# A change to a kernel

A Trainium2 kernel in Tile for eight cores. Each change is traced through the code before it is run; then its result is given, and at the end why.

## The reference

~~~python
import numpy as np
import jax
import jax.numpy as jnp
def _softmax(x, axis=-1):
    return jax.nn.softmax(x, axis=axis)
def _gelu(x):
    return jax.nn.gelu(x, approximate=True)
def _silu(x):
    return jax.nn.silu(x)
def _sigmoid(x):
    return jax.nn.sigmoid(x)
def _layernorm(x, axis=-1, eps=1e-05):
    m = jnp.mean(x, axis=axis, keepdims=True)
    v = jnp.var(x, axis=axis, keepdims=True)
    return (x - m) / jnp.sqrt(v + eps)
def _scatter_add(tgt, idx, src, axis=0):
    return tgt.at[idx].add(src)
def _segment_sum(src, seg, n):
    return jax.ops.segment_sum(src, seg, n)
kernel_name = 'mk_flamingo_gated_d1_seqx_r4_1dc17b'
def setup_float32(seed: int=0):
    np.random.seed(seed)
    _w = jnp.asarray
    def _rec_inputs():
        import jax
        import jax.numpy as jnp
        _rk = jax.random.key(0)
        x = -0.0002928 + 1 * jax.random.normal(jax.random.fold_in(_rk, 1), (4, 1024, 256), jnp.float32)
        _lenS = 1024 - jax.random.randint(jax.random.fold_in(_rk, 7), (4,), 0, max(1, 1024 // 4) + 1, jnp.int32)
        _lenS2 = 77 - jax.random.randint(jax.random.fold_in(_rk, 8), (4,), 0, max(1, 77 // 4) + 1, jnp.int32)
        _ctx_1024P = jax.random.normal(jax.random.fold_in(_rk, 11), (4, 16, 256), jnp.float32)
        _ctx_1024c = jax.random.dirichlet(jax.random.fold_in(_rk, 511), 0.3 * jnp.ones((16,), jnp.float32), (4, 77))
        _ctx_1024t = jnp.einsum('bsk,bkd->bsd', _ctx_1024c, _ctx_1024P)
        _ctx_1024t = _ctx_1024t * jax.lax.rsqrt(jnp.mean(jnp.square(_ctx_1024t)) + 1e-12) * 0.953939
        ctx_1024 = -1.39393e-06 + 0.999914 * (_ctx_1024t + 0.3 * jax.random.normal(jax.random.fold_in(_rk, 611), (4, 77, 256), jnp.float32))
        _g = jax.random.normal(jax.random.fold_in(_rk, 9001), (2, 1), jnp.float32)
        _g = jnp.sign(_g) * jnp.maximum(jnp.abs(_g), 1.0) + (_g == 0) * 1.0
        g_xattn = _g[0]
        g_ffn = _g[1]
        return (x, ctx_1024, g_xattn, g_ffn)
    x, ctx_1024, g_xattn, g_ffn = _rec_inputs()
    def _L0_xattn_setup():
        import jax, jax.numpy as jnp
        import numpy as np
        import math
        HEADS = 16
        D_MODEL = 256
        D_K = D_MODEL // HEADS
        key = jax.random.key(0)
        ks = jax.random.split(key, 11)
        B, S = (2, 512)
        s = 1.0 / math.sqrt(D_MODEL)
        return {'q': jax.random.normal(ks[0], (B, S, D_MODEL), jnp.float32), 'k': jax.random.normal(ks[1], (B, S, D_MODEL), jnp.float32), 'v': jax.random.normal(ks[2], (B, S, D_MODEL), jnp.float32), 'Wq': jax.random.normal(ks[3], (D_MODEL, D_MODEL), jnp.float32) * s, 'bq': jax.random.normal(ks[4], (D_MODEL,), jnp.float32) * s, 'Wk': jax.random.normal(ks[5], (D_MODEL, D_MODEL), jnp.float32) * s, 'bk': jax.random.normal(ks[6], (D_MODEL,), jnp.float32) * s, 'Wv': jax.random.normal(ks[7], (D_MODEL, D_MODEL), jnp.float32) * s, 'bv': jax.random.normal(ks[8], (D_MODEL,), jnp.float32) * s, 'Wo': jax.random.normal(ks[9], (D_MODEL, D_MODEL), jnp.float32) * s, 'bo': jax.random.normal(ks[10], (D_MODEL,), jnp.float32) * s}
    _L0_xattn_all = _L0_xattn_setup()
    _L0_xattn_in = {k: v for k, v in _L0_xattn_all.items() if k in ('Wq', 'bq', 'Wk', 'bk', 'Wv', 'bv', 'Wo', 'bo')}
    del _L0_xattn_all
    def _L0_ffn_setup():
        import jax, jax.numpy as jnp
        import numpy as np
        EMBED_DIM = 256
        HIDDEN_DIM = 1024
        NUM_EXPERTS = 8
        TOP_K = 2
        key = jax.random.key(0)
        ks = jax.random.split(key, 4)
        std1 = float(np.sqrt(2.0 / EMBED_DIM))
        std2 = float(np.sqrt(2.0 / HIDDEN_DIM))
        x = jax.random.normal(ks[0], (1, 512, EMBED_DIM), dtype=jnp.float32)
        w_router = jax.random.normal(ks[1], (EMBED_DIM, NUM_EXPERTS), dtype=jnp.float32) * 0.02
        w1 = jax.random.normal(ks[2], (NUM_EXPERTS, EMBED_DIM, HIDDEN_DIM), dtype=jnp.float32) * std1
        b1 = jnp.zeros((NUM_EXPERTS, HIDDEN_DIM), dtype=jnp.float32)
        w2 = jax.random.normal(ks[3], (NUM_EXPERTS, HIDDEN_DIM, EMBED_DIM), dtype=jnp.float32) * std2
        b2 = jnp.zeros((NUM_EXPERTS, EMBED_DIM), dtype=jnp.float32)
        return {'x': x, 'w_router': w_router, 'w1': w1, 'b1': b1, 'w2': w2, 'b2': b2}
    _L0_ffn_all = _L0_ffn_setup()
    _L0_ffn_in = {k: v for k, v in _L0_ffn_all.items() if k in ('w_router', 'w1', 'b1', 'w2', 'b2')}
    del _L0_ffn_all
    return {'x': x, 'ctx_1024': ctx_1024, 'g_xattn': g_xattn, 'g_ffn': g_ffn, 'L0_xattn_Wq': _L0_xattn_in['Wq'], 'L0_xattn_bq': _L0_xattn_in['bq'], 'L0_xattn_Wk': _L0_xattn_in['Wk'], 'L0_xattn_bk': _L0_xattn_in['bk'], 'L0_xattn_Wv': _L0_xattn_in['Wv'], 'L0_xattn_bv': _L0_xattn_in['bv'], 'L0_xattn_Wo': _L0_xattn_in['Wo'], 'L0_xattn_bo': _L0_xattn_in['bo'], 'L0_ffn_w_router': _L0_ffn_in['w_router'], 'L0_ffn_w1': _L0_ffn_in['w1'], 'L0_ffn_b1': _L0_ffn_in['b1'], 'L0_ffn_w2': _L0_ffn_in['w2'], 'L0_ffn_b2': _L0_ffn_in['b2']}
def reference_float32(x, ctx_1024, g_xattn, g_ffn, L0_xattn_Wq, L0_xattn_bq, L0_xattn_Wk, L0_xattn_bk, L0_xattn_Wv, L0_xattn_bv, L0_xattn_Wo, L0_xattn_bo, L0_ffn_w_router, L0_ffn_w1, L0_ffn_b1, L0_ffn_w2, L0_ffn_b2):
    import jax
    import jax.numpy as jnp
    def _L0_xattn_ref(q, k, v, Wq, bq, Wk, bk, Wv, bv, Wo, bo):
        import jax, jax.numpy as jnp
        import numpy as np
        import math
        HEADS = 16
        D_MODEL = 256
        D_K = D_MODEL // HEADS
        B, S, _ = q.shape
        def proj(x, W, b):
            y = x @ W.T + b
            return y.reshape(B, -1, HEADS, D_K).transpose(0, 2, 1, 3)
        qh, kh, vh = (proj(q, Wq, bq), proj(k, Wk, bk), proj(v, Wv, bv))
        scores = jnp.abs(jnp.einsum('bhsd,bhtd->bhst', qh, kh) / math.sqrt(D_K))
        attn = jax.nn.softmax(scores, axis=-1)
        out = jnp.einsum('bhst,bhtd->bhsd', attn, vh)
        concat = out.transpose(0, 2, 1, 3).reshape(B, S, D_MODEL)
        return concat @ Wo.T + bo
    def _L0_ffn_ref(x, w_router, w1, b1, w2, b2):
        import jax, jax.numpy as jnp
        import numpy as np
        EMBED_DIM = 256
        HIDDEN_DIM = 1024
        NUM_EXPERTS = 8
        TOP_K = 2
        orig_shape = x.shape
        xf = x.reshape(-1, EMBED_DIM)
        logits = xf @ w_router
        probs = jax.nn.softmax(logits, axis=-1)
        topk_w, topk_idx = jax.lax.top_k(probs, TOP_K)
        mask = jax.nn.one_hot(topk_idx, NUM_EXPERTS, dtype=xf.dtype)
        weights = jnp.sum(topk_w[..., None] * mask, axis=1)
        h = jnp.einsum('te,ieh->tih', xf, w1) + b1
        h = jax.nn.gelu(h)
        out = jnp.einsum('tih,ihe->tie', h, w2) + b2
        out = jnp.sum(out * weights[..., None], axis=1)
        return out.reshape(orig_shape)
    x = x + jnp.tanh(g_xattn[0]) * _L0_xattn_ref(_layernorm(x, axis=-1), ctx_1024, ctx_1024, L0_xattn_Wq, L0_xattn_bq, L0_xattn_Wk, L0_xattn_bk, L0_xattn_Wv, L0_xattn_bv, L0_xattn_Wo, L0_xattn_bo)
    x = x + jnp.tanh(g_ffn[0]) * _L0_ffn_ref(_layernorm(x, axis=-1), L0_ffn_w_router, L0_ffn_w1, L0_ffn_b1, L0_ffn_w2, L0_ffn_b2)
    return x
_drawn_inputs = setup_float32
def setup_float32(seed=0):
    import zlib
    import numpy as np
    out = dict(_drawn_inputs(seed))
    spreads = {'L0_ffn_b1': (0.0, 0.376), 'L0_ffn_b2': (0.0, 0.384)}
    factors = {}
    for name, (base, spread) in spreads.items():
        noise = np.random.default_rng([zlib.crc32(name.encode()), seed]).standard_normal(out[name].shape)
        drawn = base * np.exp(spread * noise) if base else spread * noise
        out[name] = jnp.asarray(drawn.astype(out[name].dtype))
    for name, factor in factors.items():
        out[name] = (out[name] * factor).astype(out[name].dtype)
    return out
def setup_inputs():
    return {k: jnp.asarray(v).astype(jnp.bfloat16) for k, v in setup_float32(0).items()}
def reference(**inputs):
    out = reference_float32(**{k: v.astype(jnp.float32) for k, v in inputs.items()})
    return jax.tree.map(lambda v: v.astype(jnp.bfloat16), out)
~~~

## The kernel

This version passes the check below.

~~~python
import numpy as np
import ml_dtypes
from concourse import mybir, bass
from concourse.libnrt import PhysicalAddress, get_dma_mask_from_physical, logical_to_physical_core_id
F32 = mybir.dt.float32
BF = mybir.dt.bfloat16
I32 = mybir.dt.int32
U32 = mybir.dt.uint32
AF = mybir.ActivationFunctionType
ALU = mybir.AluOpType
AX = mybir.AxisListType
NG = 2
TT = 2
G = 256
CAP = 256
R = 5
def input_shard_spec():
    return {
        "x": (("core_a", "core_b"), "hbm", None),
        "ctx_1024": (("core_a", "core_b"), None, None),
    }
def _consts():
    ident = np.eye(128, dtype=np.float32)
    iota1 = np.tile(np.arange(1, 257, dtype=np.float32), (128, 1))
    tri = np.triu(np.ones((128, 128), np.float32), 1)
    ones = np.ones((128, 128), np.float32)
    mk = (np.arange(128)[:, None] // 16 == np.arange(8)[None, :]).astype(np.float32)
    r = np.arange(640)
    head = np.where(r < 616, r // 77, -1)
    mv = (head[:, None] == np.arange(128)[None, :] // 16).astype(np.float32)
    md = (head[:, None] == np.arange(8)[None, :]).astype(np.float32)
    mvo = np.concatenate([mv, md], 1).reshape(5, 128, 136).transpose(1, 0, 2).reshape(128, 680)
    i8 = np.tile(np.arange(8, dtype=np.float32), (128, 1))
    rest = np.concatenate([iota1, tri, ones, mvo, i8], 1)
    return np.concatenate([ident, mk], 1).astype(ml_dtypes.bfloat16), rest.astype(ml_dtypes.bfloat16)
def kernel(tc, ins, outs):
    nc = tc.nc
    V = nc.vector
    S = nc.scalar
    T = nc.tensor
    PL = nc.gpsimd
    out = outs[0]
    ET = mybir.EngineType
    id_np, rest_np = _consts()
    id_d = nc.inline_tensor(id_np, "k_ident")
    rest_d = nc.inline_tensor(rest_np, "k_rest")
    CW = rest_np.shape[1]
    with (
        tc.sbuf_pool(name="sb", bufs=1) as sb,
        tc.sbuf_pool(name="rot", bufs=2) as rot,
        tc.sbuf_pool(name="rot3", bufs=4) as rot3,
        tc.sbuf_pool(name="fb", bufs=1) as fb,
        tc.psum_pool(name="ps", bufs=1) as ps,
        tc.manual_schedule(engines={ET.PE, ET.Activation, ET.DVE}),
    ):
        banks = [ps.tile([128, 512], F32, name=f"bk{i}") for i in range(8)]
        use = {"list": list(range(8)), "i": 0}
        def phase(lst):
            use["list"], use["i"] = lst, 0
        def view(b, shape, dt):
            n = int(np.prod(shape[1:]))
            ap = banks[b][:] if dt == F32 else banks[b][:].bitcast(dt)
            ap = ap[:, 0:n]
            return ap.rearrange("p (a b) -> p a b", a=shape[1]) if len(shape) == 3 else ap
        def pb(shape, dt):
            b = use["list"][use["i"] % len(use["list"])]
            use["i"] += 1
            return view(b, shape, dt)
        zb = sb.tile([128, 512], BF, name="zb")
        V.memset(zb[:], 0.0)
        mhalf = sb.tile([128, TT], F32, name="mhalf")
        V.memset(mhalf[:], -0.5)
        def busy(n):
            for _ in range(n):
                T.matmul(banks[7][:], lhsT=zb[:, 0:128], rhs=zb[:], start=True, stop=True)
        busy(7)
        x_sb = sb.tile([128, 4, 256], BF, name="x_sb")
        xv = ins["x"][:, :, :].flatten().rearrange("(p t f) -> p t f", p=128, t=4)
        wnat = {}
        for nm in ("Wk", "Wq", "Wv", "Wo"):
            wnat[nm] = sb.tile([128, 2, 256], BF, name=f"{nm}_nat")
        def ldw(nm, eng):
            eng.dma_start(out=wnat[nm][:], in_=ins[f"L0_xattn_{nm}"][:, :].rearrange("(a p) f -> p a f", p=128))
        brow = sb.tile([8, 128], BF, name="brow")
        brow_src = {}
        def ldb(i, eng):
            nm = ("bq", "bk", "bv", "bo")[i]
            eng.dma_start(out=brow[2 * i : 2 * i + 2, :], in_=ins[f"L0_xattn_{nm}"][:].rearrange("(a p) -> a p", a=2))
        c1_sb = sb.tile([128, 136], BF, name="c1_sb")
        ctx_sb = sb.tile([77, 256], BF, name="ctx_sb")
        c_sb = sb.tile([128, CW], BF, name="c_sb")
        g_b = sb.tile([128, 2], BF, name="g_b")
        bo_b = sb.tile([128, 256], BF, name="bo_b")
        wr = sb.tile([128, 2, 8], BF, name="wr")
        nc.scalar.dma_start(out=c1_sb[:], in_=id_d[:, :])
        nc.sync.dma_start(out=x_sb[:, 0:2, :], in_=xv[:, 0:2, :])
        ldb(1, PL)
        nc.scalar.dma_start(out=ctx_sb[:], in_=ins["ctx_1024"][0, :, :])
        ldw("Wk", nc.sync)
        ldb(0, PL)
        ldw("Wq", nc.sync)
        ldb(2, PL)
        ldb(3, PL)
        nc.sync.dma_start(out=x_sb[:, 2:4, :], in_=xv[:, 2:4, :])
        ldw("Wv", nc.sync)
        nc.sync.dma_start(out=c_sb[:], in_=rest_d[:, :])
        PL.dma_start(out=g_b[:, 0:1], in_=ins["g_xattn"][:].partition_broadcast(128))
        PL.dma_start(out=g_b[:, 1:2], in_=ins["g_ffn"][:].partition_broadcast(128))
        ldw("Wo", nc.sync)
        nc.sync.dma_start(out=wr[:], in_=ins["L0_ffn_w_router"][:, :].rearrange("(a p) f -> p a f", p=128))
        nc.sync.dma_start(out=bo_b[:], in_=ins["L0_xattn_bo"][:].partition_broadcast(128))
        warm = sb.tile([128, 2], F32, name="warm")
        S.activation(warm[:], zb[:, 0:2], AF.Exp)
        ident = c1_sb[:, 0:128]
        mk = c1_sb[:, 128:136]
        kblk = sb.tile([128, 2, 640], BF, name="kblk")
        ctxr = sb.tile([128, 2, 640], BF, name="ctxr")
        b1p = sb.tile([128, 1024], BF, name="b1p")
        b2p = sb.tile([128, 256], BF, name="b2p")
        PL.memset(ctxr[:, :, 616:640], 0.0)
        PL.memset(kblk[:, :, 616:640], 0.0)
        PL.memset(b1p[:], 0.0)
        PL.memset(b2p[:], 0.0)
        nc.sync.dma_start(out=b1p[0:8, :], in_=ins["L0_ffn_b1"][:, :])
        nc.sync.dma_start(out=b2p[0:8, :], in_=ins["L0_ffn_b2"][:, :])
        w1a = sb.tile([128, 8, 2, 1024], BF, name="w1a")
        w2a = sb.tile([128, 8, 8, 256], BF, name="w2a")
        w1 = [w1a[:, e] for e in range(8)]
        w2 = [w2a[:, e] for e in range(8)]
        for e in range(8):
            nc.sync.dma_start(out=w1[e], in_=ins["L0_ffn_w1"][e, :, :].rearrange("(a p) f -> p a f", p=128))
            nc.sync.dma_start(out=w2[e], in_=ins["L0_ffn_w2"][e, :, :].rearrange("(a p) f -> p a f", p=128))
        o = 0
        iota1 = c_sb[:, o : o + 256]; o += 256
        tri = c_sb[:, o : o + 128]; o += 128
        ones = c_sb[:, o : o + 128]; o += 128
        mvo = c_sb[:, o : o + 680].rearrange("p (r f) -> p r f", r=5); o += 680
        iota8 = c_sb[:, o : o + 8]; o += 8
        xg = [sb.tile([128, 2, CAP], BF, name=f"xg{i}") for i in range(2)]
        hT = [sb.tile([128, 8, CAP], BF, name=f"hT{i}") for i in range(2)]
        oT = [sb.tile([128, 2, CAP], BF, name=f"oT{i}") for i in range(2)]
        every = sb.tile([128, 8, 1024], BF, name="every")
        def fills():
            for tl in oT:
                PL.memset(tl[:], 0.0)
        wT = {nm: sb.tile([128, 2, 256], BF, name=f"{nm}T") for nm in ("Wk", "Wv", "Wq", "Wo")}
        def wtrans(nm, eng=None):
            pt = pb([128, 2, 256], BF)
            for k in range(2):
                for a in range(2):
                    T.transpose(pt[:, k, a * 128 : (a + 1) * 128], wnat[nm][:, a, k * 128 : (k + 1) * 128], ident)
            (V.tensor_copy if eng is V else S.copy)(wT[nm][:], pt[:])
        x1 = sb.tile([128, 4, 256], F32, name="x1")
        xp = sb.tile([128, 4, 256], F32, name="xp")
        xn2b = sb.tile([128, 4, 256], BF, name="xn2b")
        P = sb.tile([128, 4, 8, CAP], BF, name="P")
        fin = sb.tile([128, 4, 256], BF, name="fin")
        cnt = sb.tile([1, NG, 17], I32, name="cnt")
        shift = sb.tile([128, 1], F32, name="shift")
        V.memset(shift[:], -64.0)
        c256 = sb.tile([128, 1], BF, name="c256")
        V.memset(c256[:], 256.0)
        st = {}
        gl = sb.tile([128, 1], BF, name="gl")
        gf = sb.tile([128, 2], F32, name="gf")
        tgx = gf[:, 0:1]
        tgf = gf[:, 1:2]
        bf32 = sb.tile([128, 8], F32, name="bf32")
        bcol = sb.tile([128, 8], BF, name="bcol")
        vo = sb.tile([128, 2, R, 136], BF, name="vo")
        def prep_g1():
            V.tensor_scalar(gf[:], g_b[:], 40.0, None, ALU.min)
            S.activation(gf[:], gf[:], AF.Exp, scale=2.0)
        def prep_g2():
            V.tensor_scalar(gf[:], gf[:], 1.0, None, ALU.add)
            V.reciprocal(gf[:], gf[:])
            V.tensor_scalar(gf[:], gf[:], -2.0, 1.0, ALU.mult, ALU.add)
        kept = {}
        def per_group(g, shape, dt, name):
            if (g, name) not in kept:
                kept[g, name] = sb.tile(shape, dt, name=f"{name}{g}")
            return kept[g, name]
        def rstd_pool(var, tag, g):
            y = per_group(g, [128, TT], F32, f"y{tag}")
            V.tensor_scalar(y[:], var, 1e-5, None, ALU.add)
            PL.tensor_tensor(y[:], y[:], mhalf[:], ALU.pow)
            return y
        def prep_ctx():
            pt = pb([128, 2, 128], BF)
            for k in range(2):
                T.transpose(pt[:, k, 0:77], ctx_sb[:, k * 128 : (k + 1) * 128], ident[0:77, 0:77])
            for k in range(2):
                V.tensor_copy(
                    ctxr[:, k, 0:616].rearrange("p (h t) -> p h t", h=8),
                    pt[:, k, 0:77].unsqueeze(1).to_broadcast([128, 8, 77]),
                )
        def prep_bias():
            pt = pb([128, 8], BF)
            T.transpose(pt[:], brow[:], ident[0:8, 0:8])
            S.copy(bf32[:], pt[:])
            S.copy(bcol[:], pt[:])
        def prep_k():
            kps = pb([128, 2, 128], F32)
            for a in range(2):
                for k in range(2):
                    T.matmul(kps[:, a, 0:77], lhsT=wT["Wk"][:, k, a * 128 : (a + 1) * 128], rhs=ctxr[:, k, 0:77], start=(k == 0), stop=(k == 1))
            st["kps"] = kps
        def prep_kb(a):
            V.scalar_tensor_tensor(
                kblk[:, a, 0:616].rearrange("p (h t) -> p h t", h=8),
                st["kps"][:, a, 0:77].unsqueeze(1).to_broadcast([128, 8, 77]),
                bf32[:, 2 + a : 3 + a],
                mk.unsqueeze(2).to_broadcast([128, 8, 77]),
                ALU.add, ALU.mult,
            )
        def prep_v_mm(a):
            for p, (r0, rn) in enumerate(((0, 4), (4, 1))):
                vps = pb([128, 4, 128], F32)
                for r in range(r0, r0 + rn):
                    for k in range(2):
                        T.matmul(vps[:, r - r0, :], lhsT=ctxr[:, k, r * 128 : (r + 1) * 128], rhs=wT["Wv"][:, k, a * 128 : (a + 1) * 128], start=(k == 0), stop=(k == 1))
                st["vps", a, p] = vps
        def prep_v_ev(a):
            for p, (r0, rn) in enumerate(((0, 4), (4, 1))):
                V.tensor_tensor(vo[:, a, r0 : r0 + rn, 0:128], st["vps", a, p][:, 0:rn, :], mvo[:, r0 : r0 + rn, 0:128], ALU.mult)
        b1c = sb.tile([128, 8, 8], F32, name="b1c")
        def prep_b1():
            pt = pb([128, 8, 128], BF)
            for m in range(8):
                T.transpose(pt[:, m, :], b1p[:, m * 128 : (m + 1) * 128], ident)
            S.copy(b1c[:], pt[:, :, 0:8])
        def prep_c():
            cps = pb([128, 256], F32)
            for k in range(2):
                T.matmul(cps[:], lhsT=bcol[:, 4 + k : 5 + k].to_broadcast([128, 128]), rhs=wT["Wo"][:, k, :], start=(k == 0), stop=(k == 1))
            crow = sb.tile([128, 256], F32, name="crow")
            V.tensor_tensor(crow[:], cps[:], bo_b[:], ALU.add)
            PL.tensor_scalar(crow[:], crow[:], tgx, None, ALU.mult)
            for t in range(4):
                PL.tensor_tensor(xp[:, t, :], crow[:], x_sb[:, t, :], ALU.add)
        worh = sb.tile([128, 2, 8], BF, name="worh")
        worl = sb.tile([128, 2, 8], BF, name="worl")
        swr = sb.tile([128, 8], F32, name="swr")
        cwr = sb.tile([128, 8], F32, name="cwr")
        def prep_r1():
            rps = pb([128, 4, 8], F32)
            for j in range(2):
                for k in range(2):
                    T.matmul(rps[:, j, :], lhsT=wnat["Wo"][:, k, j * 128 : (j + 1) * 128], rhs=wr[:, k, :], start=(k == 0), stop=(k == 1))
            worf = sb.tile([128, 2, 8], F32, name="worf")
            V.tensor_scalar(worf[:], rps[:, 0:2, :], tgx, None, ALU.mult)
            V.tensor_copy(worh[:], worf[:])
            V.tensor_tensor(worl[:], worf[:], worh[:], ALU.subtract)
        def prep_r2():
            rps2 = pb([128, 3, 8], F32)
            for k in range(2):
                T.matmul(rps2[:, 0, :], lhsT=ones, rhs=wr[:, k, :], start=(k == 0), stop=(k == 1))
            for k in range(2):
                T.matmul(rps2[:, 1, :], lhsT=bcol[:, 6 + k : 7 + k].to_broadcast([128, 128]), rhs=wr[:, k, :], start=(k == 0), stop=(k == 1))
            for k in range(2):
                for i, w in enumerate((worh, worl)):
                    T.matmul(rps2[:, 2, :], lhsT=bcol[:, 4 + k : 5 + k].to_broadcast([128, 128]), rhs=w[:, k, :], start=(k == 0 and i == 0), stop=(k == 1 and i == 1))
            cw0 = sb.tile([128, 8], F32, name="cw0")
            V.tensor_copy(swr[:], rps2[:, 0, :])
            V.tensor_copy(cw0[:], rps2[:, 1, :])
            V.scalar_tensor_tensor(cwr[:], cw0[:], tgx, rps2[:, 2, :], ALU.mult, ALU.add)
        def a_ln(g):
            t0 = g * TT
            stt = rot.tile([128, TT, 6], F32, name="st")
            mv = rot.tile([128, TT, 2], F32, name="mv")
            for t in range(TT):
                V.bn_stats(stt[:, t, :], x_sb[:, t0 + t, :])
            for t in range(TT):
                V.bn_aggr(mv[:, t, :], stt[:, t, :])
            st["mv", g] = mv
            st["rs", g] = rstd_pool(mv[:, :, 1], "a", g)
        def a_xn(g):
            t0 = g * TT
            mv, rs = st["mv", g], st["rs", g]
            xn = rot.tile([128, TT, 256], BF, name="xn")
            for t in range(TT):
                V.tensor_scalar(xn[:, t, :], x_sb[:, t0 + t, :], mv[:, t, 0:1], rs[:, t : t + 1], ALU.subtract, ALU.mult)
            st["xn", g] = xn
        def a_xnT(g):
            xn = st["xn", g]
            xnT = rot.tile([128, 2, G], BF, name="xnT")
            pt = pb([128, 2, G], BF)
            for t in range(TT):
                for k in range(2):
                    T.transpose(pt[:, k, t * 128 : (t + 1) * 128], xn[:, t, k * 128 : (k + 1) * 128], ident)
            V.tensor_copy(xnT[:], pt[:])
            st["xnT", g] = xnT
        def a_q(g):
            xnT = st["xnT", g]
            qps = pb([128, 2, G], F32)
            for a in range(2):
                for k in range(2):
                    T.matmul(qps[:, a, :], lhsT=wT["Wq"][:, k, a * 128 : (a + 1) * 128], rhs=xnT[:, k, :], start=(k == 0), stop=(k == 1))
            st["qps", g] = qps
            st["qT", g] = rot.tile([128, 2, G], BF, name="qT")
            st["E", g] = rot.tile([128, 10, G], BF, name="E")
        def a_qe(g, a, eng):
            if eng is V:
                V.tensor_scalar(st["qT", g][:, a, :], st["qps", g][:, a, :], bf32[:, a : a + 1], None, ALU.add)
            else:
                S.activation(st["qT", g][:, a, :], st["qps", g][:, a, :], AF.Identity, bias=bf32[:, a : a + 1])
        def a_s(g, j):
            qT = st["qT", g]
            sp = pb([128, 2, G], F32)
            for i in range(2):
                a, r = divmod(2 * j + i, 5)
                T.matmul(sp[:, i, :], lhsT=kblk[:, a, r * 128 : (r + 1) * 128], rhs=qT[:, a, :], start=True, stop=True)
            st["sp", g, j] = sp
        def a_abs(g, j, eng):
            ab = rot3.tile([128, 2, G], F32, name="ab")
            sp = st["sp", g, j]
            if eng is S:
                S.activation(ab[:], sp[:], AF.Abs)
            else:
                V.tensor_scalar(ab[:].bitcast(I32), sp[:].bitcast(I32), 0x7FFFFFFF, None, ALU.bitwise_and)
            st["ab", g, j] = ab
        def a_exp(g, j):
            S.activation(st["E", g][:, 2 * j : 2 * j + 2, :], st["ab", g, j][:], AF.Exp, scale=0.25, bias=shift[:])
        def a_xT(g, eng):
            t0 = g * TT
            xT = rot.tile([128, 2, G], BF, name="xT")
            pt = pb([128, 2, G], BF)
            for k in range(2):
                for t in range(TT):
                    T.transpose(pt[:, k, t * 128 : (t + 1) * 128], x_sb[:, t0 + t, k * 128 : (k + 1) * 128], ident)
            (V.tensor_copy if eng is V else S.copy)(xT[:], pt[:])
            st["xT", g] = xT
        def a_av(g, t):
            E = st["E", g]
            av = pb([128, 2, 136], F32)
            for a in range(2):
                for r in range(R):
                    T.matmul(av[:, a, :], lhsT=E[:, a * 5 + r, t * 128 : (t + 1) * 128], rhs=vo[:, a, r, :], start=(r == 0), stop=(r == 4))
            st["av", g, t] = av
            if t == 0:
                st["at", g] = rot.tile([128, TT, 256], BF, name="at")
        def a_norm(g, t):
            av = st["av", g, t]
            if t == 0:
                st["rd", g] = rot.tile([128, TT, 2, 8], F32, name="rd")
            rd = st["rd", g][:, t]
            V.reciprocal(rd, av[:, :, 128:136])
            V.tensor_tensor(
                st["at", g][:, t, :].rearrange("p (a h d) -> p a h d", a=2, h=8),
                av[:, :, 0:128].rearrange("p a (h d) -> p a h d", h=8),
                rd.unsqueeze(3).to_broadcast([128, 2, 8, 16]),
                ALU.mult,
            )
        def a_ok(g):
            fl = per_group(g, [128, TT * 16], BF, "fl")
            V.tensor_scalar(fl[:], st["rd", g][:].rearrange("p t a h -> p (t a h)"), 1e-30, 0.0, ALU.is_ge, ALU.is_equal)
            st["fl", g] = fl
        def a_atT(g, eng):
            at = st["at", g]
            atT = per_group(g, [128, 2, G], BF, "atT")
            pt = pb([128, 2, G], BF)
            for t in range(TT):
                for k in range(2):
                    T.transpose(pt[:, k, t * 128 : (t + 1) * 128], at[:, t, k * 128 : (k + 1) * 128], ident)
            (V.tensor_copy if eng is V else S.copy)(atT[:], pt[:])
            st["atT", g] = atT
        def a_o(g):
            xT, atT = st["xT", g], st["atT", g]
            op = pb([128, TT, 256], F32)
            for t in range(TT):
                for k in range(2):
                    T.matmul(op[:, t, :], lhsT=atT[:, k, t * 128 : (t + 1) * 128], rhs=wT["Wo"][:, k, :], start=(k == 0), stop=(k == 1))
            st["op", g] = op
            lp = pb([128, TT, 8], F32)
            for t in range(TT):
                ts = slice(t * 128, (t + 1) * 128)
                mm = [(xT, wr), (atT, worh), (atT, worl)]
                for i, (l_, r_) in enumerate(mm):
                    for k in range(2):
                        T.matmul(lp[:, t, :], lhsT=l_[:, k, ts], rhs=r_[:, k, :], start=(i == 0 and k == 0), stop=(i == 2 and k == 1))
            st["lp", g] = lp
        def a_x1(g):
            t0 = g * TT
            V.scalar_tensor_tensor(x1[:, t0 : t0 + TT, :], st["op", g][:], tgx, xp[:, t0 : t0 + TT, :], ALU.mult, ALU.add)
        def a_u(g):
            u = per_group(g, [128, TT, 8], F32, "u")
            V.tensor_tensor(u[:], st["lp", g][:], cwr[:].unsqueeze(1).to_broadcast([128, TT, 8]), ALU.add)
            st["u", g] = u
        def a_ln2(g):
            t0 = g * TT
            st2 = per_group(g, [128, TT, 6], F32, "st2")
            mv2 = per_group(g, [128, TT, 2], F32, "mv2")
            for t in range(TT):
                V.bn_stats(st2[:, t, :], x1[:, t0 + t, :])
            for t in range(TT):
                V.bn_aggr(mv2[:, t, :], st2[:, t, :])
            st["mv2", g] = mv2
            st["rs2", g] = rstd_pool(mv2[:, :, 1], "b", g)
            nm2 = per_group(g, [128, TT], F32, "nm2")
            V.tensor_scalar(nm2[:], mv2[:, :, 0], -1.0, None, ALU.mult)
            st["nm2", g] = nm2
        def a_top2(g):
            u, nm2 = st["u", g], st["nm2", g]
            m8 = per_group(g, [128, TT, 8], F32, "m8")
            i8 = per_group(g, [128, TT, 8], U32, "i8")
            for t in range(TT):
                V.scalar_tensor_tensor(u[:, t, :], swr[:], nm2[:, t : t + 1], u[:, t, :], ALU.mult, ALU.add)
            for t in range(TT):
                V.max(m8[:, t, :], u[:, t, :])
            for t in range(TT):
                V.max_index(i8[:, t, :], m8[:, t, :], u[:, t, :])
            mask = per_group(g, [128, TT, 8], BF, "mask")
            m12 = per_group(g, [128, TT, 2, 8], BF, "m12")
            V.tensor_tensor(m12[:], iota8.unsqueeze(1).unsqueeze(1).to_broadcast([128, TT, 2, 8]), i8[:, :, 0:2].unsqueeze(3).to_broadcast([128, TT, 2, 8]), ALU.is_equal)
            V.tensor_tensor(mask[:], m12[:, :, 0, :], m12[:, :, 1, :], ALU.add)
            st["m12", g] = m12
            st["m8", g] = m8
            st["mask", g] = mask
        def a_pos_mm(g):
            pp = pb([128, 7, 8], F32)
            T.matmul(pp[0:1, 3:7, :].rearrange("p a b -> p (a b)"), lhsT=c256[:], rhs=st["fl", g][:], start=True, stop=True)
            m12 = st["m12", g]
            for w, terms in ((2, ((ones, 0), (ones, 1))), (1, ((ones, 0), (tri, 1))), (0, ((tri, 0),))):
                mm = [(l_, m12[:, t, c, :]) for l_, t in terms for c in range(2)]
                for i, (l_, r_) in enumerate(mm):
                    T.matmul(pp[:, w, :], lhsT=l_, rhs=r_, start=(i == 0), stop=(i == len(mm) - 1))
            st["pp", g] = pp
        def a_nmr(g):
            nmr = per_group(g, [128, TT], F32, "nmr")
            V.tensor_tensor(nmr[:], st["nm2", g][:], st["rs2", g][:], ALU.mult)
            st["nmr", g] = nmr
        def a_xn2(g, t, eng):
            t0 = g * TT
            mv2, rs2 = st["mv2", g], st["rs2", g]
            if eng is S:
                S.activation(xn2b[:, t0 + t, :], x1[:, t0 + t, :], AF.Identity, bias=st["nmr", g][:, t : t + 1], scale=rs2[:, t : t + 1])
            else:
                V.tensor_scalar(xn2b[:, t0 + t, :], x1[:, t0 + t, :], mv2[:, t, 0:1], rs2[:, t : t + 1], ALU.subtract, ALU.mult)
        def a_pos(g):
            pp = st["pp", g]
            V.tensor_scalar(cnt[0:1, g, 0:8], pp[0:1, TT, :], 1.0, None, ALU.max)
            V.tensor_scalar(cnt[0:1, g, 9:17], pp[0:1, TT, :], 128.0, None, ALU.max)
            V.tensor_reduce(cnt[0:1, g, 8:9], pp[0:1, 2:7, :].rearrange("p a b -> p (a b)"), AX.X, ALU.max)
            pos = per_group(g, [128, TT, 8], F32, "pos")
            V.scalar_tensor_tensor(pos[:], pp[:, 0:TT, :], 1.0, st["mask", g][:], ALU.add, ALU.mult)
            st["pos", g] = pos
        def a_d(g):
            d = per_group(g, [128, TT, 8], F32, "d")
            for t in range(TT):
                V.tensor_scalar(d[:, t, :], st["u", g][:, t, :], st["m8", g][:, t, 0:1], st["rs2", g][:, t : t + 1], ALU.subtract, ALU.mult)
            th = per_group(g, [128, TT, 8], F32, "th")
            S.activation(th[:], d[:], AF.Tanh, scale=0.5)
            st["th", g] = th
        def a_gate(g):
            th = st["th", g]
            ea = per_group(g, [128, TT, 8], F32, "ea")
            eb = per_group(g, [128, TT, 8], F32, "eb")
            V.tensor_scalar(eb[:], th[:], -1.0, 1.0, ALU.mult, ALU.add)
            V.reciprocal(eb[:], eb[:])
            V.scalar_tensor_tensor(ea[:], th[:], 1.0, eb[:], ALU.add, ALU.mult)
            sm = per_group(g, [128, TT], F32, "sm")
            V.tensor_reduce(sm[:], ea[:], AX.X, ALU.add)
            V.reciprocal(sm[:], sm[:])
            V.tensor_scalar(sm[:], sm[:], tgf, None, ALU.mult)
            gate = per_group(g, [128, TT, 8], BF, "gate")
            for t in range(TT):
                V.scalar_tensor_tensor(gate[:, t, :], ea[:, t, :], sm[:, t : t + 1], st["mask", g][:, t, :], ALU.mult, ALU.mult)
            st["gate", g] = gate
        vsr = [V.shape_register(e) for e in range(16)]
        def a_P(g, e):
            t0 = g * TT
            vr = vsr[8 * g + e]
            for t in range(TT):
                if 8 * g + e == 0:
                    V.tensor_scalar(P[:, t0 + t, e, :], iota1, st["pos", g][:, t, e : e + 1], None, ALU.is_equal)
                    continue
                V.tensor_scalar(P[:, t0 + t, e, :].shape_from_register(vr), iota1.shape_from_register(vr), st["pos", g][:, t, e : e + 1], None, ALU.is_equal)
        xps = view(5, [128, 2, CAP], F32)
        ops = view(6, [128, 2, CAP], F32)
        yps = view(7, [128, TT, 256], F32)
        hb = {"i": 0}
        psr = [T.shape_register(e) for e in range(16)]
        zsr = [T.shape_register(16 + e) for e in range(16)]
        asr = [S.shape_register(e) for e in range(16)]
        asr1 = [S.shape_register(16 + e) for e in range(16)]
        def a_true(g):
            qT = st["qT", g]
            for t in range(TT):
                ts = slice(t * 128, (t + 1) * 128)
                for a in range(2):
                    ab = fb.tile([128, 8, 77], F32, name="fab")
                    mx = fb.tile([128, 8], F32, name="fmx")
                    Eb = fb.tile([128, 640], BF, name="fE")
                    ET_ = fb.tile([128, R, 128], BF, name="fET")
                    rf = fb.tile([128, 8], F32, name="frd")
                    for c in range(2):
                        sp = view(3 + c, [128, 4, 77], F32)
                        T.matmul(sp, lhsT=qT[:, a, ts], rhs=kblk[:, a, c * 308 : c * 308 + 308].rearrange("p (h t) -> p h t", h=4), start=True, stop=True)
                        S.activation(ab[:, 4 * c : 4 * c + 4, :], sp, AF.Abs)
                    V.tensor_reduce(mx[:], ab[:], AX.X, ALU.max)
                    V.tensor_tensor(ab[:], ab[:], mx[:].unsqueeze(2).to_broadcast([128, 8, 77]), ALU.subtract)
                    V.memset(Eb[:, 616:640], 0.0)
                    S.activation(Eb[:, 0:616].rearrange("p (h t) -> p h t", h=8), ab[:], AF.Exp, scale=0.25)
                    pt = view(5, [128, R, 128], BF)
                    for r in range(R):
                        T.transpose(pt[:, r, :], Eb[:, r * 128 : (r + 1) * 128], ident)
                    V.tensor_copy(ET_[:], pt)
                    av = view(6, [128, 136], F32)
                    for r in range(R):
                        T.matmul(av[:, :], lhsT=ET_[:, r, :], rhs=vo[:, a, r, :], start=(r == 0), stop=(r == R - 1))
                    V.reciprocal(rf[:], av[:, 128:136])
                    V.tensor_tensor(
                        st["at", g][:, t, a * 128 : (a + 1) * 128].rearrange("p (h d) -> p h d", h=8),
                        av[:, 0:128].rearrange("p (h d) -> p h d", h=8),
                        rf[:].unsqueeze(2).to_broadcast([128, 8, 16]),
                        ALU.mult,
                    )
            for fn in (lambda: a_atT(g, V), lambda: a_o(g), lambda: a_x1(g), lambda: a_u(g), lambda: a_ln2(g), lambda: a_top2(g),
                       lambda: a_nmr(g), lambda: a_xn2(g, 0, V), lambda: a_xn2(g, 1, V), lambda: a_d(g), lambda: a_gate(g)):
                phase([3, 4])
                fn()
        def a_dense(g):
            t0 = g * TT
            pt = view(5, [128, 2, G], BF)
            xT2 = fb.tile([128, 2, G], BF, name="fxT")
            for t in range(TT):
                for k in range(2):
                    T.transpose(pt[:, k, t * 128 : (t + 1) * 128], xn2b[:, t0 + t, k * 128 : (k + 1) * 128], ident)
            V.tensor_copy(xT2[:], pt)
            h = hT[0]
            S.activation(gl[:], zb[:, 0:1], AF.Gelu_apprx_tanh)
            with tc.For_i(0, 8, 1) as e:
                e1 = bass.ds(e, 1)
                for m in range(8):
                    hp = view(3 + m % 2, [128, G], F32)
                    for k in range(2):
                        T.matmul(hp, lhsT=w1a[:, e1, k, m * 128 : (m + 1) * 128].rearrange("p a b -> p (a b)"), rhs=xT2[:, k, :], start=(k == 0), stop=(k == 1))
                    S.activation(h[:, m, :], hp, AF.Gelu_apprx_tanh, bias=b1c[:, m, e1])
                for t in range(TT):
                    yp = view(5 + t, [128, 256], F32)
                    T.matmul(yp, lhsT=ident[:, e1].to_broadcast([128, 128]), rhs=b2p[:], start=True, stop=False)
                    for m in range(8):
                        T.matmul(yp, lhsT=h[:, m, t * 128 : (t + 1) * 128], rhs=w2a[:, e1, m, :].rearrange("p a b -> p (a b)"), start=False, stop=(m == 7))
                    V.scalar_tensor_tensor(x1[:, t0 + t, :], yp, st["gate", g][:, t, e1], x1[:, t0 + t, :], ALU.mult, ALU.add)
            S.activation(gl[:], zb[:, 0:1], AF.Gelu_apprx_tanh)
            V.memset(st["mask", g][:], 0.0)
        why = "counts are clamped to >= 1 or >= 128 and, like the 0/1 flags, are sums over at most 256"
        def shapes_v(vs, g):
            for q in range(2):
                V.move_shape(vsr[8 * g + 4 * q : 8 * g + 4 * q + 4], [[(1, vs[4 * q + i]), (1, 1), (1, 1), (1, 1)] for i in range(4)])
        def shapes_pa(vs, g):
            for q in range(2):
                r = slice(8 * g + 4 * q, 8 * g + 4 * q + 4)
                T.move_shape(psr[r], [[(1, vs[4 * q + i]), (1, 1), (1, 1), (1, 1)] for i in range(4)])
                T.move_shape(zsr[r], [[(0, vs[4 * q + i]), (1, 1), (1, 1), (1, 1)] for i in range(4)])
                S.move_shape(asr1[r], [[(1, vs[4 * q + i]), (1, 1), (1, 1), (1, 1)] for i in range(4)])
                S.move_shape(asr[r], [[(1, vs[4 * q + i]), (CAP, 2), (1, 1), (1, 1)] for i in range(4)])
        def load(ap, engines, lo):
            return nc.values_load_multi_w_load_instructions(ap, engines=engines, min_val=lo, max_val=CAP, skip_runtime_bounds_check_because=why)[1]
        ENG = (ET.PE, ET.Activation, ET.DVE, ET.Pool, ET.SP)
        most = {}
        def counts(g):
            vs = load(cnt[0:1, g, :], ENG, 0)
            with tc.If(vs[8] > 128):
                a_true(g)
                a_dense(g)
            shapes_v(vs[9:], g)
            shapes_pa(vs[:8], g)
        def m_gather(i):
            g, e = divmod(i, 8)
            t0 = g * TT
            pr, ar = psr[i], asr[i]
            for k in range(2):
                for t in range(TT):
                    T.matmul(xps[:, k, :].shape_from_register(pr), lhsT=xn2b[:, t0 + t, k * 128 : (k + 1) * 128], rhs=P[:, t0 + t, e, :].shape_from_register(pr), start=(t == 0), stop=(t == TT - 1))
            S.activation(xg[i % 2][:].shape_from_register(ar), xps[:].shape_from_register(ar), AF.Identity)
        def m_w1(i):
            g, e = divmod(i, 8)
            b = i % 2
            pr, ar = psr[i], asr[i]
            for m2_ in range(4):
                hl = (3, 4) if i < 6 else (3, 4, 0)
                hp = view(hl[hb["i"] % len(hl)], [128, 2, CAP], F32)
                hb["i"] += 1
                on_act = m2_ % 2 == 1
                for mi in range(2):
                    m = m2_ * 2 + mi
                    if not on_act:
                        T.matmul(hp[:, mi, :].shape_from_register(pr), lhsT=b1p[:, m * 128 : (m + 1) * 128], rhs=ident[:, e : e + 1].to_broadcast([128, CAP]).shape_from_register(zsr[i]), start=True, stop=False)
                    for k in range(2):
                        T.matmul(hp[:, mi, :].shape_from_register(pr), lhsT=w1[e][:, k, m * 128 : (m + 1) * 128], rhs=xg[b][:, k, :].shape_from_register(pr), start=(on_act and k == 0), stop=(k == 1))
                if on_act:
                    for mi in range(2):
                        m = m2_ * 2 + mi
                        S.activation(hT[b][:, m, :].shape_from_register(asr1[i]), hp[:, mi, :].shape_from_register(asr1[i]), AF.Gelu_apprx_tanh, bias=b1c[:, m, e : e + 1])
                    continue
                S.activation(hT[b][:, 2 * m2_ : 2 * m2_ + 2, :].shape_from_register(ar), hp[:].shape_from_register(ar), AF.Gelu_apprx_tanh)
        def m_w2(i):
            g, e = divmod(i, 8)
            b = i % 2
            pr, ar = psr[i], asr[i]
            for f in range(2):
                T.matmul(ops[:, f, :].shape_from_register(pr), lhsT=b2p[:, f * 128 : (f + 1) * 128], rhs=ident[:, e : e + 1].to_broadcast([128, CAP]).shape_from_register(zsr[i]), start=True, stop=False)
                for m in range(8):
                    T.matmul(ops[:, f, :].shape_from_register(pr), lhsT=w2[e][:, m, f * 128 : (f + 1) * 128], rhs=hT[b][:, m, :].shape_from_register(pr), start=False, stop=(m == 7))
            S.activation(oT[b][:].shape_from_register(ar), ops[:].shape_from_register(ar), AF.Identity)
        def m_S(i):
            g, e = divmod(i, 8)
            t0 = g * TT
            sps = view(2, [128, 512], F32)
            sv = sps[:, 0:128].bitcast(BF)
            for t in range(TT):
                T.transpose(sv[:, t * 128 : (t + 1) * 128], P[:, t0 + t, e, 0:128], ident)
            for t in range(TT):
                T.matmul(sps[:, 128:129], lhsT=P[:, t0 + t, e, 0:128], rhs=st["gate", g][:, t, e : e + 1], start=(t == 0), stop=(t == TT - 1))
            Sm = rot3.tile([128, 256], BF, name="Sm")
            gs = rot3.tile([128, 1], F32, name="gs")
            V.tensor_copy(Sm[:], sv)
            V.tensor_copy(gs[:], sps[:, 128:129])
            st["S", i] = Sm
            st["gs", i] = gs
        def m_oT(i):
            ots = (view(2, [128, 512], F32)[:, 256:384] if i < 5 else view(1, [128, 512], F32)[:, 0:128]).bitcast(BF)
            for f in range(2):
                T.transpose(ots[:, f * 128 : (f + 1) * 128], oT[i % 2][:, f, 0:128], ident)
            O = rot.tile([128, 256], BF, name="O")
            V.tensor_scalar(O[:], ots[:], st["gs", i][:], None, ALU.mult)
            st["O", i] = O
        def m_scatter(i):
            e = i % 8
            if e == 0:
                T.matmul(yps[:].rearrange("p a b -> p (a b)"), lhsT=ident, rhs=zb[:], start=True, stop=False, skip_group_check=True)
            for t in range(TT):
                T.matmul(yps[:, t, :], lhsT=st["S", i][:, t * 128 : (t + 1) * 128], rhs=st["O", i][:], start=False, stop=(e == 7), skip_group_check=True)
        def m_fin(g):
            t0 = g * TT
            V.tensor_tensor(fin[:, t0 : t0 + TT, :], yps[:], x1[:, t0 : t0 + TT, :], ALU.add)
        a_ln(0)
        prep_ctx()
        prep_bias()
        wtrans("Wk")
        wtrans("Wq")
        busy(2)
        a_xn(0)
        prep_k()
        prep_g1()
        prep_kb(0)
        a_xnT(0)
        busy(2)
        a_ln(1)
        a_q(0)
        a_qe(0, 0, V)
        a_qe(0, 1, S)
        busy(2)
        prep_kb(1)
        a_s(0, 0)
        a_s(0, 1)
        wtrans("Wv")
        a_abs(0, 0, S)
        a_exp(0, 0)
        a_abs(0, 1, V)
        a_s(0, 2)
        a_s(0, 3)
        a_exp(0, 1)
        a_abs(0, 2, V)
        a_s(0, 4)
        prep_v_mm(0)
        for a in range(2):
            PL.tensor_copy(vo[:, a, :, 128:136], mvo[:, :, 128:136])
        a_abs(0, 3, V)
        a_exp(0, 2)
        prep_v_ev(0)
        a_xn(1)
        a_exp(0, 3)
        a_abs(0, 4, S)
        prep_v_mm(1)
        prep_v_ev(1)
        a_exp(0, 4)
        a_xnT(1)
        wtrans("Wo", V)
        busy(3)
        a_q(1)
        a_av(0, 0)
        prep_g2()
        a_norm(0, 0)
        a_av(0, 1)
        a_qe(1, 1, S)
        a_qe(1, 0, S)
        a_norm(0, 1)
        prep_c()
        prep_r1()
        a_xT(0, V)
        phase([0, 1, 2])
        phase([7])
        a_ok(0)
        phase([0, 1, 2])
        a_s(1, 0)
        a_abs(1, 0, V)
        a_s(1, 1)
        a_abs(1, 1, S)
        phase([3, 4, 5, 6])
        a_atT(0, V)
        a_exp(1, 0)
        phase([0, 1, 2])
        a_s(1, 2)
        phase([5, 6])
        prep_r2()
        phase([3, 4])
        a_o(0)
        a_abs(1, 2, S)
        a_exp(1, 1)
        a_x1(0)
        a_u(0)
        phase([0, 1, 2])
        prep_b1()
        a_s(1, 3)
        a_s(1, 4)
        a_abs(1, 3, S)
        a_exp(1, 2)
        phase([5, 6])
        a_xT(1, S)
        busy(3)
        a_ln2(0)
        a_abs(1, 4, S)
        a_exp(1, 3)
        a_exp(1, 4)
        S.activation(gl[:], st["E", 1][:, 9, 0:1], AF.Gelu_apprx_tanh)
        a_top2(0)
        phase([3, 4])
        a_pos_mm(0)
        busy(3)
        a_nmr(0)
        a_xn2(0, 0, V)
        a_pos(0)
        a_P(0, 0)
        a_xn2(0, 1, V)
        counts(0)
        a_P(0, 1)
        a_P(0, 2)
        a_d(0)
        a_gate(0)
        phase([0, 1])
        fills()
        for r in range(8):
            PL.memset(every[:, r, :], 0.0)
        ov = out[:, :, :].flatten().rearrange("(r p f) -> p r f", r=8, p=128)
        recvs = []
        with tc.collective(replica_groups=[list(range(8))], shared_outs=[every[:]], sems=2) as cc:
            def send(g):
                cols = slice(g * 512, g * 512 + 512)
                for arm in tc.SwitchCoreId([ET.Pool], n=256):
                    rank = arm.logical % 8
                    root = logical_to_physical_core_id(arm.logical - rank, arm.node_id_4 & 1, trn_type="TRN2")
                    pa = PhysicalAddress.from_phys(root)
                    if rank == 0:
                        cc.wait_entry_barrier(synchronizes=[every[:, :, cols]])
                        cc.wait_inc(cc.sems[g], sum(recv_counts(arm)), acquire=[every[:, :, cols]])
                    else:
                        cc.remote_dma(
                            every[:, rank, cols], fin[:, 2 * g : 2 * g + 2, :].rearrange("p t f -> p (t f)"),
                            remote_sem=cc.sems[g], pid=pa.pnc, routing_id=pa.rid,
                            dma_engine_mask=get_dma_mask_from_physical(arm.pa.phys, root),
                        )
            def recv_counts(arm):
                base = arm.logical - arm.logical % 8
                ph = [logical_to_physical_core_id(base + r, arm.node_id_4 & 1, trn_type="TRN2") for r in range(8)]
                return [bin(get_dma_mask_from_physical(p, ph[0])).count("1") for p in ph[1:]]
            def store(g):
                cols = slice(g * 512, g * 512 + 512)
                nc.sync.dma_start(out=ov[:, 1:8, cols], in_=every[:, 1:8, cols])
                nc.sync.dma_start(out=ov[:, 0, cols], in_=fin[:, 2 * g : 2 * g + 2, :].rearrange("p t f -> p (t f)"))
            N = 8 * NG
            m_gather(0)
            for i in range(N + 2):
                if i < N:
                    m_w1(i)
                    m_S(i)
                    if i + 3 < N:
                        a_P((i + 3) // 8, (i + 3) % 8)
                if i + 1 < N:
                    m_gather(i + 1)
                if i > 1:
                    m_oT(i - 2)
                if 0 < i <= N:
                    m_w2(i - 1)
                if i > 1:
                    m_scatter(i - 2)
                    if (i - 2) % 8 == 7:
                        m_fin((i - 2) // 8)
                        send((i - 2) // 8)
                if i == 0:
                    a_av(1, 0)
                    a_av(1, 1)
                    a_norm(1, 0)
                    a_norm(1, 1)
                    a_ok(1)
                if i == 1:
                    a_atT(1, V)
                if i == 2:
                    a_o(1)
                    a_x1(1)
                    a_u(1)
                    a_ln2(1)
                if i == 3:
                    a_top2(1)
                    a_nmr(1)
                if i == 4:
                    a_pos_mm(1)
                    a_pos(1)
                    a_xn2(1, 0, V)
                    a_xn2(1, 1, V)
                    counts(1)
                    a_d(1)
                if i == 5:
                    a_gate(1)
            for g in range(NG):
                store(g)
~~~

## The check

Each version is built for the chip and then run in the instruction-level simulator with its race detector on. The run must end, and the outputs must be finite and agree with the reference within bounds. A version can fail by a data race, a semaphore race, a deadlock, NaN or inf, wrong values, a read of memory that it has not written, or a refusal by the build. The simulator fills memory that was never written with NaN and refuses most reads of bytes that still belong to an earlier tile. Tile gives a tile its slot at its first write; tiles of one tag take their slots in the order in which the code first writes them, while other ready work may be reordered; a deadlock over slots is found when the kernel is built. The race detector takes semaphore waits and drains, with what follows from them, as order. Queue order serves between TensorE's matmuls and transposes, except in the row-tile case below; on another engine it does not order a compute instruction's write after an earlier compute instruction's read, whatever the distance. It also counts as data races, when nothing orders them, two engines on one PSUM bank and 32-partition quadrant, reads included; two matmuls from different row tiles of one tiling mode into one bank and quadrant; and two Pool instructions in which different Q7 cores both read or both write the same 16 partitions, the cores being counted from each operand's start partition. A wait on an engine's compute instruction covers its earlier compute instructions. Most reads of SBUF or PSUM bytes last written under another tensor's name are refused, padding included.

## Change 1, to the kernel above

~~~diff
--- before.py
+++ after.py
@@ -143,6 +143,8 @@
         def fills():
             for tl in oT:
                 PL.memset(tl[:], 0.0)
+            for t in range(2 * TT):
+                PL.memset(P[:, t].rearrange("p e c -> p (e c)").bitcast(F32), 0.0)
         wT = {nm: sb.tile([128, 2, 256], BF, name=f"{nm}T") for nm in ("Wk", "Wv", "Wq", "Wo")}
         def wtrans(nm, eng=None):
             pt = pb([128, 2, 256], BF)
@@ -155,7 +157,7 @@
         xn2b = sb.tile([128, 4, 256], BF, name="xn2b")
         P = sb.tile([128, 4, 8, CAP], BF, name="P")
         fin = sb.tile([128, 4, 256], BF, name="fin")
-        cnt = sb.tile([1, NG, 17], I32, name="cnt")
+        cnt = sb.tile([1, NG, 9], I32, name="cnt")
         shift = sb.tile([128, 1], F32, name="shift")
         V.memset(shift[:], -64.0)
         c256 = sb.tile([128, 1], BF, name="c256")
@@ -439,7 +441,6 @@
         def a_pos(g):
             pp = st["pp", g]
             V.tensor_scalar(cnt[0:1, g, 0:8], pp[0:1, TT, :], 1.0, None, ALU.max)
-            V.tensor_scalar(cnt[0:1, g, 9:17], pp[0:1, TT, :], 128.0, None, ALU.max)
             V.tensor_reduce(cnt[0:1, g, 8:9], pp[0:1, 2:7, :].rearrange("p a b -> p (a b)"), AX.X, ALU.max)
             pos = per_group(g, [128, TT, 8], F32, "pos")
             V.scalar_tensor_tensor(pos[:], pp[:, 0:TT, :], 1.0, st["mask", g][:], ALU.add, ALU.mult)
@@ -527,7 +528,7 @@
                 for k in range(2):
                     T.transpose(pt[:, k, t * 128 : (t + 1) * 128], xn2b[:, t0 + t, k * 128 : (k + 1) * 128], ident)
             V.tensor_copy(xT2[:], pt)
-            h = hT[0]
+            h = fb.tile([128, 8, G], BF, name="fh")
             S.activation(gl[:], zb[:, 0:1], AF.Gelu_apprx_tanh)
             with tc.For_i(0, 8, 1) as e:
                 e1 = bass.ds(e, 1)
@@ -543,7 +544,9 @@
                         T.matmul(yp, lhsT=h[:, m, t * 128 : (t + 1) * 128], rhs=w2a[:, e1, m, :].rearrange("p a b -> p (a b)"), start=False, stop=(m == 7))
                     V.scalar_tensor_tensor(x1[:, t0 + t, :], yp, st["gate", g][:, t, e1], x1[:, t0 + t, :], ALU.mult, ALU.add)
             S.activation(gl[:], zb[:, 0:1], AF.Gelu_apprx_tanh)
-            V.memset(st["mask", g][:], 0.0)
+            T.matmul(yps[:].rearrange("p a b -> p (a b)"), lhsT=ident, rhs=zb[:], start=True, stop=False, skip_group_check=True)
+            V.memset(oT[1][:], 0.0)
+            V.memset(st["gs", 8 * g + 7][:], 0.0)
         why = "counts are clamped to >= 1 or >= 128 and, like the 0/1 flags, are sums over at most 256"
         def shapes_v(vs, g):
             for q in range(2):
@@ -561,11 +564,13 @@
         most = {}
         def counts(g):
             vs = load(cnt[0:1, g, :], ENG, 0)
-            with tc.If(vs[8] > 128):
+            st["bad", g] = vs[8]
+            shapes_v(vs[:8], g)
+            shapes_pa(vs[:8], g)
+        def redo(g):
+            with tc.If(st["bad", g] > 128):
                 a_true(g)
                 a_dense(g)
-            shapes_v(vs[9:], g)
-            shapes_pa(vs[:8], g)
         def m_gather(i):
             g, e = divmod(i, 8)
             t0 = g * TT
@@ -737,8 +742,6 @@
         counts(0)
         a_P(0, 1)
         a_P(0, 2)
-        a_d(0)
-        a_gate(0)
         phase([0, 1])
         fills()
         for r in range(8):
@@ -771,6 +774,8 @@
                 nc.sync.dma_start(out=ov[:, 0, cols], in_=fin[:, 2 * g : 2 * g + 2, :].rearrange("p t f -> p (t f)"))
             N = 8 * NG
             m_gather(0)
+            a_d(0)
+            a_gate(0)
             for i in range(N + 2):
                 if i < N:
                     m_w1(i)
@@ -780,6 +785,8 @@
                 if i + 1 < N:
                     m_gather(i + 1)
                 if i > 1:
+                    if (i - 2) % 8 == 7:
+                        redo((i - 2) // 8)
                     m_oT(i - 2)
                 if 0 < i <= N:
                     m_w2(i - 1)
~~~

### Trace

1. The diff, in order.
   - `fills` gains four Pool memsets over `P[:, t]`, t = 0..3, each 8 x 256 bf16 viewed as 1024 F32.
   - `cnt` shrinks from 17 to 9 columns per group.
   - `a_pos` loses the write of columns 9:17, the counts clamped to 128.
   - `a_dense` uses a new `fb` tile `fh` [128, 8, 256] BF in place of `hT[0]`.
   - `a_dense` ends with a zeroing matmul into `yps` (bank 7) and memsets of `oT[1]` and `st["gs", 8g+7]`, in place of zeroing `mask`.
   - `counts` keeps the load, stores `vs[8]`, and gives the DVE shape registers `vs[:8]`.
   - The `If` moves to `redo(g)`, called before `m_oT` of expert 7 of each group.
   - `a_d(0)` and `a_gate(0)` move from before `fills()` to after `m_gather(0)`.

2. Operands of the new memsets. `P` is SBUF, and Pool may write SBUF. `P[:, t]` is 2048 contiguous bf16 per partition, 4096 bytes, so the F32 view has 1024 elements and starts at a multiple of 4096 bytes within the tile. `P` is assigned after the `def fills` text but before the call, so the name resolves. The operand itself is legal.

3. What the memsets are for. With `shapes_v(vs[:8], g)` a one-hot column block is written only up to `max(count, 1)` columns, while `m_S` still transposes `P[:, t0 + t, e, 0:128]`. For a count of 60, columns 60..127 must come from elsewhere, and the memset supplies zeros for them. The question is whether the memset precedes every `a_P` in program order.

4. The call order in the straight-line part, quoted: `a_P(0, 0)`, `a_xn2(0, 1, V)`, `counts(0)`, `a_P(0, 1)`, `a_P(0, 2)`, `phase([0, 1])`, `fills()`. Three `a_P` calls come before `fills()`. `a_P(0, 0)` writes all 256 columns of `P[:, 0, 0, :]` and `P[:, 1, 0, :]`; `a_P(0, 1)` and `a_P(0, 2)` write the first count columns for e = 1 and 2. Then `PL.memset` for t = 0 and t = 1 covers e = 0..7 of those token tiles, e = 0, 1, 2 included.

5. Could the memset run early and so be harmless? Pool is not in `manual_schedule`, so its instructions may be moved among ready work. The memset writes bytes that DVE wrote earlier in the code, however, and the tracked write-after-write dependency holds it behind those DVE writes. Its place in the code therefore decides the contents: after `fills()`, `P` for group 0, e = 0, 1, 2 is all zero. No later line rewrites them: the loop calls `a_P((i + 3) // 8, (i + 3) % 8)`, which at i = 0 is expert 3 of group 0, at i = 5 is expert 0 of group 1, and at i = 12 is expert 7 of group 1.

6. Consequences for i = 0. `m_gather(0)` follows `fills()` and uses `rhs=P[:, t0 + t, 0, :]`, now zero, so `xps` and `xg[0]` are zero over the counted columns. `m_w1(0)` gives gelu of the bias, which is finite. `m_S(0)` transposes `P[:, t, 0, 0:128]` into a zero `Sm`, and its gate matmul with the same zeros gives `gs` = 0. `m_oT(0)` yields `O` = 0, and `m_scatter(0)` adds zero to `yps`. Experts 1 and 2 end likewise. Every group 0 token routed to experts 0, 1 or 2 loses that share of its FFN output.

7. Other trips. At i = 3 (e = 3) `a_P` came after the memset, so columns below the count are one-hot and the rest zero, as `m_S` needs. Group 1 (t = 2, 3) is written by `a_P` only from i = 5 on, so the memset of those tiles comes first. The loss is confined to three experts of group 0.

8. Does anything mask the loss? `redo(0)` runs the dense path only if `st["bad", 0] > 128`. That value is the maximum over the expert counts and the 256-weighted flags, none of which depends on `P`; the zeroing does not trigger it. With 256 tokens and two choices over 8 experts, a mean count is 64, so the branch is normally skipped.

9. `cnt` at 9 columns: `a_pos` writes 0:8 and 8:9, and `load(cnt[0:1, g, :])` reads exactly those nine. `shapes_v` indexes `vs[4*q+i]` up to 7. This closes.

10. The moved `a_d(0)` and `a_gate(0)`: the first reader of `st["gate", 0]` is `m_S(0)`, issued in the loop after both. `a_d` reads `u`, `m8` and `rs2`, all earlier and in per-group tiles that are not recycled. This closes.

11. `redo(0)` at i = 9, if taken: `gs` has four slots and has been written for 6, 7, 8, 9 among the latest, so `gs` 7 is live. `oT[1]` holds expert 7, because `m_w2(8)` writes `oT[0]` only afterwards. The matmul with `start=True` clears the bank 7 sums and writes zeros, and `O` for expert 7 becomes zero, so `fin` takes `x1` alone. Banks 3 to 6 are evacuated by issued activations, with tracked waits between engines.

12. `fh` is 8 x 256 x 2 = 4096 bytes per partition. The large buffers (`w1a` 32 KiB, `w2a` 32, `P` 16, `every` 16, then tens of KiB of smaller ones) come to roughly 190 KiB, against about 208 KiB usable as the Trainium skill's SBUF page gives it. `fh` is first written inside the `For_i` and read in the same trip; how the builder treats that slot is not in the printed lines, and no verdict rests on it.

13. Races around the memset: its readers `m_gather` and `m_S` are on TensorE and its earlier writers on DVE, both through tracked tile accesses, so ordering is inserted. The four Pool memsets touch different bytes and all span 128 partitions from partition 0, so each core keeps its own 16 partitions.

14. Weighing. The one certain fault is that the zeroing of `P` follows three of the writes it was meant to precede. It is ordered, so no race; it writes zeros, so no NaN; the bytes are written, so no refused read. With about 3 of 8 experts lost for half the tokens, gate tanh of magnitude at least about 0.76, and an FFN output of order one, the error should be far beyond rounding. The forecast is finite wrong values.

Verdict before the run: it gives wrong values (chance of passing: 4 in 100).

### Result

The version gave wrong values.

~~~text
AssertionError: relative error 1.292385e-01 > 2e-2
assert 0.12923853222598605 < 0.02
~~~

## Trying a fix

Step 5 of the trace found this: `fills()` zeroes group 0's one-hot blocks for experts 0, 1 and 2 after their three `a_P` calls. The relative error 1.292385e-01 against 2e-2 fits those missing shares. The zeros must precede every `a_P`; beside the `vo` copies they do.

~~~diff
--- before.py
+++ after.py
@@ -144,6 +144,4 @@
             for tl in oT:
                 PL.memset(tl[:], 0.0)
-            for t in range(2 * TT):
-                PL.memset(P[:, t].rearrange("p e c -> p (e c)").bitcast(F32), 0.0)
         wT = {nm: sb.tile([128, 2, 256], BF, name=f"{nm}T") for nm in ("Wk", "Wv", "Wq", "Wo")}
         def wtrans(nm, eng=None):
@@ -673,4 +671,6 @@
         for a in range(2):
             PL.tensor_copy(vo[:, a, :, 128:136], mvo[:, :, 128:136])
+        for t in range(2 * TT):
+            PL.memset(P[:, t].rearrange("p e c -> p (e c)").bitcast(F32), 0.0)
         a_abs(0, 3, V)
         a_exp(0, 2)
~~~

All four memsets now stand before `a_P(0, 0)`, so each one-hot block is written over zeros and the columns past its count stay zero for `m_S`. The tracked write order makes DVE wait for Pool. No tile is added, and all four memsets start at partition 0. The risk left is a second fault that the wrong values hid, perhaps in `redo` or its four-slot `gs`; the recount of its slots and banks found none. Chance of passing: 87 in 100.

The patched version passed the check.

The run confirms the reordering: with the four memsets ahead of `a_P(0, 0)` the outputs agree with the reference (the patched version was not run on a chip). It cures the fault. Each `a_P` waits for zeros it needs or overwrites, and the change keeps all it set out to do except the memsets' place in `fills()`. The pass does not show `redo` right when taken.

## Why change 1 failed

The last write in program order fixes what `P` holds, and the write-after-write order that Tile tracks keeps it so, although Pool's ready work may be reordered. Before the change `fills()` touched only `oT`, and the DVE counts clamped to 128 let `a_P` itself write all the columns that `m_S` reads. A chip would be harmed too, since the ordered program itself erases the data.

The trace in hindsight. The forecast was right. Steps 4 to 6 decided it, and they hold: call order, the tracked order of the writes, and the loop's `a_P` indices starting at expert 3. Step 11's slots and banks also hold on a recount: at i = 9 `m_w1` and `m_S` come before `redo(0)`, and `S.activation` evacuates banks 3 and 4 in `m_w1`, bank 5 in `m_gather(10)` and bank 6 in `m_w2(7)`, all issued before it.

Step 12's total of roughly 190 KiB was an estimate, not a sum; the build's success settles that space sufficed.

To carry over. When a change adds a one-time clearing of a buffer inside an existing helper, find where that helper is called and list every write of the buffer that precedes the call.
